# A change to a kernel

A Trainium2 kernel in raw Bass. Each change is traced through the code before it is run; then its result is given, and at the end why.

## The inputs

From the reference program:

~~~python
kernel_name = 'mk_xattn_ffn_d2_seqx_r4_a27e50'
~~~

The reference program's inputs, by name, type and shape:

~~~text
x: float32 [8, 256, 256]
ctx_1024: float32 [8, 256, 256]
mask_Bx1xSxS2_bf1: bool [8, 1, 256, 256]
L0_xattn_Wq: float32 [256, 256]
L0_xattn_bq: float32 [256]
L0_xattn_Wk: float32 [256, 256]
L0_xattn_bk: float32 [256]
L0_xattn_Wv: float32 [256, 256]
L0_xattn_bv: float32 [256]
L0_xattn_Wo: float32 [256, 256]
L0_xattn_bo: float32 [256]
L0_ffn_gate_w: float32 [256, 8]
L0_ffn_w1: float32 [8, 256, 1024]
L0_ffn_w2: float32 [8, 1024, 256]
L1_xattn_wq: float32 [256, 256]
L1_xattn_bq: float32 [256]
L1_xattn_wk: float32 [256, 256]
L1_xattn_bk: float32 [256]
L1_xattn_wv: float32 [256, 256]
L1_xattn_bv: float32 [256]
L1_xattn_wo: float32 [256, 256]
L1_xattn_bo: float32 [256]
L1_xattn_time_decay: float32 []
L1_ffn_wq: float32 [256, 256]
L1_ffn_bq: float32 [256]
L1_ffn_wk: float32 [256, 256]
L1_ffn_bk: float32 [256]
L1_ffn_wv: float32 [256, 256]
L1_ffn_bv: float32 [256]
L1_ffn_wo: float32 [256, 256]
L1_ffn_bo: float32 [256]
L1_ffn_ln1_g: float32 [256]
L1_ffn_ln1_b: float32 [256]
L1_ffn_ln2_g: float32 [256]
L1_ffn_ln2_b: float32 [256]
L1_ffn_wr: float32 [256, 8]
L1_ffn_w1: float32 [8, 256, 1024]
L1_ffn_b1: float32 [8, 1024]
L1_ffn_w2: float32 [8, 1024, 256]
L1_ffn_b2: float32 [8, 256]
~~~

## The kernel

This version passes the check below. Parts that the changes do not touch are left out, as marked.

~~~python
import concourse.bass as bass
from concourse import mybir
from contextlib import ExitStack
F32 = mybir.dt.float32
BF16 = mybir.dt.bfloat16
U8 = mybir.dt.uint8
U32 = mybir.dt.uint32
ALU = mybir.AluOpType
ACT = mybir.ActivationFunctionType
AX = mybir.AxisListType
P = 128
NB = 8
T = 256
C = 256
TT = T // P
CT = C // P
NH = 16
HD = C // NH
NE = 8
FF = 1024
FT = FF // P
CAP0 = 64
SLOT = 512
ST = SLOT // P
NT = NB * TT
# ... lines 26 to 31 stand in the diff
ROUTE_STEPS = PICK_STEPS + 5 + 6 + 4
# ... lines 33 to 35 left out
Q_TERM = [0, 0, 1, 0, 2, 1]
# ... lines 37 to 43 stand in the diff
NCF = _at
def wait(eng, sem, value):
    if isinstance(value, int) and value <= 0:
        return
    eng.wait_ge(sem, value)
def alone(eng):
    eng.nop(nofuse=True)
class Steps:
    def __init__(self, eng, sem, base):
        self.eng, self.sem, self.base, self.k = eng, sem, base, 0
    def step(self, ins, by=1):
        ins.then_inc(self.sem, by)
        self.k += by
    def settle(self):
        self.eng.wait_ge(self.sem, self.base + self.k)
class Turn:
    def __init__(self, m, par, phase=0):
        self.m, self.par, self.phase = m, par, phase
        self.n = 2 * m + par
    def next(self, k=1):
        q = self.par + k
        return Turn(self.m + q // 2, q % 2, self.phase)
    def batch(self, layer):
        return self.n - NB * layer
    def done(self, ahead):
        k = self.n + ahead
        if isinstance(k, int):
            k = min(max(k, NB * self.phase), NB if self.phase == 0 else 3 * NB)
        return k
# ... lines 73 to 103 left out
def routed(layer, n):
    return n if layer == 0 else n - NB
# ... lines 106 to 116 stand in the diff
            return ctx.enter_context(nc.sbuf_tensor(name, shape, dt))
        def sem(name):
            return ctx.enter_context(nc.semaphore(name))
        Xall = sb("Xall", [P, NT, C])
        XNall = sb("XNall", [P, NT, C])
        XINT = sb("XINT", [P, CT * NE * SLOT])
        YALL = sb("YALL", [P, NB * (NE // 2) * C])
        STK = sb("STK", [P, 2 * 2 * NH * T], BF16)
        WREG = sb("WREG", [P, 2 * (CT * FF + FT * C)])
# ... lines 126 to 128 left out
        QS = [stk[:, r, 0] for r in range(2)]
        KS = [stk[:, r, 1] for r in range(2)]
# ... lines 131 to 134 left out
        def carve(region, start, *shape, dt=F32):
            size = 1
            for s in shape:
                size *= s
            v = region[:, start:start + (size if dt == F32 else size // (2 if dt == BF16 else 4))]
            if dt != F32:
                v = v.bitcast(dt)
            names = "abcdef"[:len(shape)]
            if len(shape) > 1:
                kw = {names[i]: shape[i] for i in range(1, len(shape))}
                v = v.rearrange(f"p ({' '.join(names)}) -> p {' '.join(names)}", **kw)
            return v
        CTX = [carve(WREG, 512 * r, CT, T) for r in range(2)]
# ... lines 148 to 153 stand in the diff
        XRS = carve(WREG, 7168, TT, C)
        OQ = carve(WREG, 7680, 2, T)
        MASKU = [carve(YALL, 256 * r, 2, TT, T, dt=U8) for r in range(2)]
        BMK = [carve(YALL, 512 + 512 * r, 2, TT, T, dt=BF16) for r in range(2)]
        GSEL = [carve(YALL, 2048 * (1 + r), TT, NE, CAP0) for r in range(2)]
        XST = [carve(YALL, 6144 + 512 * r, TT, C) for r in range(2)]
# ... lines 160 to 166 stand in the diff
        CHOSEN = carve(YALL, 7680, T)[0:NB * NE]
        POS = carve(YALL, 7936, T)[0:NB * NE]
# ... lines 169 to 179 left out
        LOC = carve(XINT, 5376, 2, NT, NE)
# ... lines 181 to 194 stand in the diff
        ONES = sb("ONES", [P, P])
        POWH = sb("POWH", [P, TT])
        def cst(name):
# ... lines 198 to 207 stand in the diff
        NMT = sb("NMT", [NPART * NH, T], BF16)
# ... lines 209 to 225 left out
        PS = [ctx.enter_context(nc.psum_tensor(f"PS{i}", [P, 512], F32)) for i in range(2)]
        PTT = [ctx.enter_context(nc.psum_tensor(f"PTT{i}", [P, 2, 512], F32)) for i in range(2)]
        PO = ctx.enter_context(nc.psum_tensor("PO", [P, 512], F32))
        PM = ctx.enter_context(nc.psum_tensor("PM", [P, 512], F32))
        nm_bf = PO[:, :].bitcast(BF16)[0:NPART * NH, 2 * T:3 * T]
        s_const = sem("const_loaded")
        s_x0 = sem("x_first_loaded")
        s_x = sem("x_loaded")
        s_w = [sem(f"attn_weights_loaded{i}") for i in range(3)]
        s_ctx = [sem(f"ctx_loaded{r}") for r in range(2)]
        s_msk = [sem(f"mask_loaded{r}") for r in range(2)]
# ... lines 237 to 241 left out
        g_mask = sem("mask_converted")
        g_rstd = sem("rstd_ready")
        g_copy = sem("router_input_kept")
# ... lines 245 to 251 stand in the diff
        v_lnr = sem("router_norm_step")
        v_xn = sem("attn_input_ready")
        v_xr = sem("router_input_ready")
# ... lines 255 to 259 left out
        v_res = sem("residual_added")
        a_split = sem("parts_rounded")
        a_exp = sem("probs_ready")
        p_a = sem("projection_written")
        p_s = sem("scores_written")
# ... lines 265 to 267 left out
        p_wo = sem("attn_out_ready")
# ... lines 269 to 275 stand in the diff
        v_gsel = sem("gather_matrix_ready")
# ... lines 277 to 287 left out
        s_lnp = sem("norm_params_loaded")
# ... lines 289 to 295 left out
        v_out = sem("output_rows_ready")
# ... lines 297 to 305 stand in the diff
            step(base, 0, False)
# ... lines 307 to 317 left out
        def _(sp):
            def held(sem, value):
                wait(sp, sem, value)
                alone(sp)
# ... lines 322 to 327 stand in the diff
                r = layer % 2
                sp.dma_start(WQKV[r][:, :, :, :], wqkv[layer].rearrange("w (a p) c -> p w a c", p=P)).then_inc(s_w[layer], 16)
# ... lines 330 to 335 stand in the diff
                if lc is not None:
                    held(v_nmt, t.n + 1)
                    sp.dma_start(QS[t.par][KSTK:KSTK + NPART, :, :], NMT[:, :]).then_inc(s_nml[t.par], 16)
# ... lines 339 to 344 left out
                if lp == 1:
                    held(v_wct, z.n - NB)
                    b = z.batch(1)
                    for dst, src in ((BPOS, posd), (BPRB, prbd)):
                        v = src.rearrange("(b i h) t -> b h i t", b=NB, h=2)
                        for half in range(2):
                            sp.dma_start(dst[half * 64:half * 64 + 64, :, :], v[b, half].partition_broadcast(64)).then_inc(s_bc, 16)
                if lp == 1 and isinstance(z.n, int) and z.n == NB + 1:
# ... lines 353 to 359 stand in the diff
                        for dst, w, term in ((QS, 0, Q_TERM), (KS, 1, K_TERM)):
                            sp.dma_start(dst[q.par][j * HD:(j + 1) * HD, :, :], QKP[term[j]][:, w, :, :]).then_inc(s_stk[q.par], 16)
# ... lines 362 to 370 stand in the diff
            def load_expert(e, m, par, layer):
                held(p_y, ST * (2 * m + par - 1))
                sp.dma_start(W1[par], w1[layer, e].rearrange("(a p) f -> p a f", p=P)).then_inc(s_ew[par], 16)
                sp.dma_start(W2[par], w2[layer, e].rearrange("(f p) c -> p f c", p=P)).then_inc(s_ew[par], 16)
# ... lines 375 to 377 left out
            sp.dma_start(posd, POS).then_inc(s_rows, 16)
            sp.dma_start(prbd, PTK).then_inc(s_rows, 16)
            with sp.Fori(1, NE // 2) as m:
                load_expert(2 * m, m, 0, 0)
# ... lines 382 to 387 stand in the diff
            half = NE // 2
# ... lines 389 to 419 left out
        def _(pool):
            nc.gpsimd.memset(ONES[:, :], 1.0).then_inc(g_const, 1)
            nc.gpsimd.memset(POWH[:, :], -0.5).then_inc(g_const, 1)
            def rstd(sem_ve, value):
                pool.wait_ge(sem_ve, value)
                nc.gpsimd.tensor_tensor(RSTD[:, :], VE[:, :], POWH[:, :], ALU.pow).then_inc(g_rstd, 1)
            pool.wait_ge(g_const, 2)
# ... lines 427 to 450 stand in the diff
                    convert_mask(q, 1)
# ... lines 452 to 457 stand in the diff
                for i in range(NT):
                    nc.gpsimd.indirect_dma_start(
                        out=zbuf, out_offset=bass.IndirectOffsetOnAxis(ap=IDX[0][:, k, i:i + 1], axis=0),
                        in_=XNall[:, i, :], in_offset=None, bounds_check=NE * SLOT - 1, oob_is_err=False).then_inc(s_scat, 16)
# ... lines 462 to 470 left out
        def _(act):
            def body(t, lp, la, ls, lc, lo):
# ... lines 473 to 489 stand in the diff
                    act.wait_ge(p_a, 4 * q.n + 3)
# ... lines 491 to 548 left out
            def step(layer):
                def go(m, par, last):
                    q = Turn(m, par)
                    if not last:
                        hidden(q.next().m, q.next().par, layer)
                        if layer == 1 and not (isinstance(m, int) and m > NE // 2 and par == 0):
                            turned(q.next(2).m, q.next(2).par)
                return go
# ... lines 557 to 560 left out
            def first():
# ... lines 562 to 566 left out
        def _(dve):
# ... lines 568 to 571 left out
                c.step(nc.vector.memset(VA[r][:, :, :, :], 0.0))
# ... lines 573 to 579 stand in the diff
            c.settle()
# ... lines 581 to 586 left out
            c.step(nc.vector.tensor_scalar(TDP[:, 0:3], TDB[:, :], -1.0, None, ALU.mult))
# ... lines 588 to 595 stand in the diff
            def norm_begin(src, sem, base):
                s = Steps(dve, sem, base)
                alone(dve)
                for a in range(TT):
                    s.step(nc.vector.bn_stats(STATS[:, a, :], src(a)))
                s.settle()
                alone(dve)
                for a in range(TT):
                    s.step(nc.vector.bn_aggr(MV[:, a, :], STATS[:, a, :]))
# ... lines 605 to 622 stand in the diff
                    return (2 * t.n + 2, t.n + NB + 3, 3 * t.n - 19)[lo]
                p = t.done(3)
                return p + max(0, p - 2 * NB) + (min(max(t.n - 1, 0), NB) if t.phase == 0 else NB + max(0, t.n - 1 - 2 * NB))
            def body(t, lp, la, ls, lc, lo):
                lr = routes(lo)
                z, q, y = t.next(3), t.next(2), t.next(-1)
                r = None if la is None else la % 2
                before = t.done(2) + 16 * t.done(1)
                powers = powers_before(t, lo)
                first = isinstance(t.n, int)
# ... lines 633 to 651 left out
                def turn_group(g):
                    dve.wait_ge(p_pv, 8 * t.n + 2 * g + 2)
                    if g == 0:
                        wait(dve, v_ot, HEAD_STEPS * t.n)
                    elif g == 2:
                        dve.wait_ge(v_ot, HEAD_STEPS * t.n + 5)
                    nc.vector.transpose(OQ[:, g % 2, :], PO[:, 0:T]).then_inc(v_ot, 1)
# ... lines 659 to 672 stand in the diff
                    dve.wait_ge(p_nm, t.n + 1)
# ... lines 674 to 682 stand in the diff
                        nc.vector.tensor_tensor(xv, xv, pv, ALU.add).then_inc(v_res, 1)
# ... lines 684 to 702 stand in the diff
                    b = y.batch(lr)
# ... lines 704 to 710 stand in the diff
                    nc.vector.scalar_tensor_tensor(WCT[z.par].rearrange("p i t -> p (i t)"), BPOS.rearrange("p i t -> p (i t)"),
                                                   cst("slot"), BPRB.rearrange("p i t -> p (i t)"),
                                                   ALU.is_equal, ALU.mult).then_inc(v_wct, 1)
                scores(1)
                if lc is not None:
                    turn_group(0)
# ... lines 717 to 727 stand in the diff
                    normalise(t, 0)
                if lp == 1:
                    dve.wait_ge(p_comb, z.n - NB + 1)
                    xv = Xall[:, bass.ts(z.batch(1), TT), :]
# ... lines 732 to 759 stand in the diff
                    nc.vector.tensor_copy(LOG[:, bass.ts(b, TT), :],
                                          PM[:, 0:TT * NE].rearrange("p (a e) -> p a e", a=TT)).then_inc(v_log, 1)
# ... lines 762 to 769 stand in the diff
                    nc.vector.tensor_tensor(
# ... lines 771 to 821 left out
            def expert_out(layer):
                def go(m, par, last):
                    e = 2 * m + par
                    for st in range(ST):
                        bk = (PS[0], PS[1], PO, PM)[st]
# ... lines 827 to 837 left out
                return go
# ... lines 839 to 845 stand in the diff
            s = Steps(dve, v_rt, 0)
# ... lines 847 to 858 left out
                s.step(nc.vector.tensor_tensor(EQ, EQ, cst("rev").unsqueeze(1).to_broadcast([P, NT, NE]), ALU.mult))
# ... lines 860 to 918 left out
# ... lines 919 to 925 stand in the diff
                if w == 0:
                    pe.wait_ge(a_bank, 3 * q.n + 1)
                    src = XNT
                elif la < 2:
                    pe.wait_ge(s_ctx[q.par], 16 * (q.m + 1))
                    src = CTX[q.par]
                else:
                    src = XNT
                bk = PS[1 - w]
# ... lines 935 to 939 left out
            def values(q, la):
                kv = XNT if la == 2 else CTX[q.par]
                for tk in range(TT):
                    for a in range(CT):
# ... lines 944 to 964 stand in the diff
                    if k < 2 and projected is not None:
# ... lines 966 to 986 stand in the diff
                if pr % 2 == 0:
                    wait(pe, v_ot, HEAD_STEPS * t.n + (-3, 1, 2, 6)[pr // 2])
# ... lines 989 to 994 left out
            def body(t, lp, la, ls, lc, lo):
                lr = routes(lo)
                z, q, y = t.next(3), t.next(2), t.next(-1)
                before = t.done(2) + 16 * t.done(1)
# ... lines 999 to 1006 stand in the diff
# ... lines 1007 to 1018 left out
                if la is not None:
                    project(q, la, 1)
# ... lines 1021 to 1029 stand in the diff
                    shifted(t, lc, 0)
                    for pr in range(NH // 2):
# ... lines 1032 to 1038 stand in the diff
                        if pr == 3 and lr is not None:
                            router_turn(y, lr)
                        if pr == 5 and lr is not None:
                            router_logits(y, lr)
# ... lines 1043 to 1049 stand in the diff
                        router_turn(y, lr)
# ... lines 1051 to 1059 left out
                elif lr is not None:
# ... lines 1061 to 1067 stand in the diff
                        ins = nc.tensor.transpose(PM[:, ct * T + a * P:ct * T + (a + 1) * P], XRS[:, a, ct * P:(ct + 1) * P], ident)
# ... lines 1069 to 1140 left out
            def step(layer):
                def go(m, par, last):
                    q = Turn(m, par)
                    if not last:
                        hidden(q.next().m, q.next().par, layer)
                    for st in range(ST):
                        outputs(m, par, layer, st)
                        if st == 2 and layer == 1 and not last and not (isinstance(m, int) and m > NE // 2 and par == 0):
                            turn_inputs(q.next(2).m, q.next(2).par)
                return go
# ... lines 1151 to 1156 left out
            def first():
# ... lines 1158 to 1161 left out
def layout(inputs):
    import numpy as np
    a = {k: np.asarray(v) for k, v in inputs.items()}
# ... lines 1165 to 1181 stand in the diff
    p = np.arange(P)
    def put(name, value):
        cf[:, CF[name][0]:CF[name][1]] = value
# ... lines 1185 to 1187 left out
    put("slot", (p % CAP0)[:, None])
# ... lines 1189 to 1203 stand in the diff
        "w2": c(np.stack([a["L0_ffn_w2"], a["L1_ffn_w2"]])), "b2": c(a["L1_ffn_b2"]),
    }
def kernel(**inputs):
# ... lines 1207 to 1210 left out
    args = [nc.dram_tensor(f"in_{n}", v.shape, mybir.dt.from_np(v.dtype), kind="ExternalInput").ap() for n, v in arrays.items()]
    args.append(nc.dram_tensor("out_0", (NB, T, C), F32, kind="ExternalOutput").ap())
# ... lines 1213 to 1215 left out
~~~

## The check

Each version is built for the chip and then run in the instruction-level simulator with its race detector on. The run must end, and the outputs must be finite and agree with the reference within bounds. A version can fail by a data race, a semaphore race, a deadlock, NaN or inf, wrong values, a read of memory that it has not written, or a refusal by the build. The simulator fills memory that was never written with NaN and refuses most reads of bytes that still belong to an earlier tile. The race detector takes semaphore waits and drains, with what follows from them, as order. Queue order serves between TensorE's matmuls and transposes, except in the row-tile case below; on another engine it does not order a compute instruction's write after an earlier compute instruction's read, whatever the distance. It also counts as data races, when nothing orders them, two engines on one PSUM bank and 32-partition quadrant, reads included; two matmuls from different row tiles of one tiling mode into one bank and quadrant; and two Pool instructions in which different Q7 cores both read or both write the same 16 partitions, the cores being counted from each operand's start partition. A wait on an engine's compute instruction covers its earlier compute instructions. Most reads of SBUF or PSUM bytes last written under another tensor's name are refused, padding included.

## Change 1, to the kernel above

~~~diff
--- before.py
+++ after.py
@@ -26,6 +26,8 @@
 TERMS = 6
 KSTK = TERMS * HD
 NPART = 3
+KDEC = 2 * NPART
+PAIRS = NH // 8
 TOPK_STEPS = 6 + 2 * (CAP0 // 8) + 4
 PICK_STEPS = 5 + 5 + 6
 HEAD_STEPS = 2 * (2 + 3)
@@ -37,7 +39,7 @@
 K_TERM = [0, 1, 0, 2, 0, 1]
 CF = {}
 _at = 0
-for _name, _w in (("ident", P), ("tri", P), ("iota", CAP0), ("slot", 1), ("rev", NE), ("base", NE),
+for _name, _w in (("ident", P), ("tri", P), ("iota", CAP0), ("slot", 1), ("rev", NE), ("base", NE), ("part", NPART),
                   ("keep", 2 * NE * NT)):
     CF[_name] = (_at, _at + _w)
     _at += _w
@@ -106,11 +108,12 @@
 def routes(lo):
     return None if lo == 1 else lo
 def bass_two_layer_cross_attention_moe(
-    nc, x, ctxT, maskp, cf, cb, wqkv, wo, bqk, bv, gates, td, lnp, w1, b1, w2, b2, out,
+    nc, x, ctxT, maskp, cf, cb, cd, wqkv, wo, bo, bqk, bv, gates, td, lnp, w1, b1, w2, b2, out,
 ):
     posd = nc.dram_tensor("slot_of_token", [NB * NE, T], F32, kind="Internal").ap()
     prbd = nc.dram_tensor("prob_of_token", [NB * NE, T], F32, kind="Internal").ap()
     zbuf = nc.dram_tensor("expert_inputs", [NE * SLOT, C], F32, kind="Internal").ap()
+    decay_rows = nc.dram_tensor("decay_rows", [KDEC, 2, T], BF16, kind="Internal").ap()
     ybuf = nc.dram_tensor("expert_outputs", [NE * SLOT, C], F32, kind="Internal").ap()
     with ExitStack() as ctx:
         def sb(name, shape, dt=F32):
@@ -148,6 +151,8 @@
         BPOS = carve(WREG, 1024, NE // 2, T)
         BPRB = carve(WREG, 2048, NE // 2, T)
         WCT = [carve(WREG, 3072 + 1024 * r, NE // 2, T) for r in range(2)]
+        CD = carve(WREG, 3072, 2, 2, T, dt=BF16)
+        DROW = carve(WREG, 3584, 2, T, dt=BF16)
         XNT = carve(WREG, 5120, CT, T)
         QK32 = carve(WREG, 5632, 2, TT, T)
         XNS = carve(WREG, 6656, TT, C)
@@ -160,7 +165,9 @@
         LNP = carve(YALL, 0, 4, C)
         UALL = carve(XINT, 0, NT, C)
         PT = [carve(XINT, 4096 + 1024 * r, 2, TT, T) for r in range(2)]
-        OT = carve(XINT, 6144, 4, T)
+        OT = carve(XINT, 6144, PAIRS, T)
+        OC = carve(XINT, 6656, T // 32, 2, HD)
+        DECAY = carve(XINT, 7680, TT, T)
         XRT = carve(XINT, 7168, CT, T)
         PTK = carve(YALL, 7168, T)[0:NB * NE]
         WORK = carve(YALL, 7424, T)[0:NB * NE]
@@ -181,14 +188,15 @@
         TMP = carve(XINT, 5632, 2, NT, NE)
         GOT = [carve(XINT, 4096 * w, NT, C) for w in range(2)]
         WQKV = [sb(f"WQKV{r}", [P, 3, CT, C]) for r in range(2)]
-        WO = [sb(f"WO{r}", [P, 4, C]) for r in range(2)]
+        WO = [sb(f"WO{r}", [P, PAIRS, C]) for r in range(2)]
+        BO = [sb(f"BO{r}", [P, C]) for r in range(2)]
         BQK = [sb(f"BQK{r}", [P, 2, CT]) for r in range(2)]
         BQ4 = [sb(f"BQ4{r}", [P, CT]) for r in range(2)]
         BV = [sb(f"BV{r}", [P, C]) for r in range(2)]
         GATE = sb("GATE", [P, 2, CT, NE])
         TD = sb("TD", [P, 1])
         cfs = sb("cfs", [P, NCF])
-        cbs = sb("cbs", [P, P + TT * T], BF16)
+        cbs = sb("cbs", [P, P + TT * T + TT * P], BF16)
         TDI = sb("TDI", [P, NPART, P], BF16)
         TDP = sb("TDP", [P, NPART + 2])
         TDB = sb("TDB", [P, NPART], BF16)
@@ -198,10 +206,14 @@
             return cfs[:, CF[name][0]:CF[name][1]]
         ident, tri = cst("ident"), cst("tri")
         identb = cbs[:, 0:P]
-        dist = cbs[:, P:].rearrange("p (a t) -> p a t", a=TT)
+        dist = cbs[:, P:P + TT * T].rearrange("p (a t) -> p a t", a=TT)
+        corr = cbs[:, P + TT * T:].rearrange("p (a t) -> p a t", a=TT)
         QKP = [sb(f"QKP{i}", [P, 2, CT, T], BF16) for i in range(NPART)]
         VA = [sb(f"VA{r}", [P, TT, NH, 32]) for r in range(2)]
-        RS = sb("RS", [P, 2 * T // 32])
+        RS = sb("RS", [P, 2, T // 32])
+        JUNK = sb("JUNK", [P, TT, 2, T], BF16)
+        PSEL = sb("PSEL", [KDEC, 1])
+        TDP6 = sb("TDP6", [KDEC, NPART])
         MX = sb("MX", [P, TT, NH])
         NM = sb("NM", [P, 2, TT, NH])
         NMP = sb("NMP", [P, TT, NPART, NH], BF16)
@@ -245,7 +257,15 @@
         v_const = sem("dve_constants")
         v_bank = sem("score_bank_read_dve")
         a_bank = sem("score_bank_read_act")
-        v_split = sem("parts_subtracted")
+        g_split = sem("parts_subtracted")
+        g_aff = sem("scaled")
+        g_xn = sem("attn_input_scaled")
+        g_xr = sem("router_input_scaled")
+        g_bo = sem("output_bias_added")
+        g_base = sem("output_base_ready")
+        v_decay = sem("decay_rows_ready")
+        s_dec = sem("decay_rows_stored")
+        s_drow = sem("decay_rows_loaded")
         v_nm = sem("negmax_step")
         v_nmt = sem("negmax_rows_ready")
         v_lnp = sem("prep_norm_step")
@@ -269,7 +289,6 @@
         p_rt = sem("router_input_turned")
         p_log = sem("logits_ready")
         p_comb = sem("combine_ready")
-        v_base = sem("output_base_ready")
         v_topk = sem("topk_step")
         a_topk = sem("router_exp_ready")
         p_topk = sem("topk_turned")
@@ -297,9 +316,7 @@
         s_out = sem("output_stored")
         block = ctx.enter_context(nc.Block())
         def nln(layer, n):
-            return 5 * n if layer < 2 else 13 * n - (13 - 5) * 2 * NB
-        def nrt(k, layer):
-            return 5 * k if layer == 0 else 7 * k - 2 * NB
+            return 5 * n if layer < 2 else 11 * n - (11 - 5) * 2 * NB
         def expert_rounds(eng, first, step, layer):
             base = NE // 2 * layer
             first()
@@ -322,6 +339,7 @@
             sp.dma_start(Xall[:, 0:TT, :], x[0].rearrange("(a p) c -> p a c", p=P)).then_inc(s_x0, 16)
             sp.dma_start(cfs[:, :], cf).then_inc(s_const, 16)
             sp.dma_start(cbs[:, :], cb.bitcast(BF16)).then_inc(s_const, 16)
+            sp.dma_start(CD[0:KDEC], cd.bitcast(BF16)).then_inc(s_const, 16)
             sp.dma_start(TD[:, :], td.partition_broadcast(P)).then_inc(s_const, 16)
             sp.dma_start(GATE[:, :, :, :], gates.rearrange("l (a p) e -> p l a e", p=P)).then_inc(s_const, 16)
             def load_attn(layer):
@@ -330,6 +348,7 @@
                 sp.dma_start(BQK[r][:, :, :], bqk[layer]).then_inc(s_w[layer], 16)
                 sp.dma_start(BV[r][:, :], bv[layer].partition_broadcast(P)).then_inc(s_w[layer], 16)
                 sp.dma_start(WO[r][:, :, :], wo[layer]).then_inc(s_w[layer], 16)
+                sp.dma_start(BO[r][:, :], bo[layer].partition_broadcast(P)).then_inc(s_w[layer], 16)
             load_attn(0)
             def body(t, lp, la, ls, lc, lo):
                 z, q = t.next(3), t.next(2)
@@ -353,7 +372,7 @@
                     held(p_comb, 1)
                     sp.dma_start(LNP, lnp.partition_broadcast(P)).then_inc(s_lnp, 16)
                 if la is not None:
-                    held(v_split, 2 * (q.n + 1))
+                    held(g_split, 2 * (q.n + 1))
                     held(a_split, 2 * (q.n + 1))
                     held(p_st, 8 * (q.n - 1))
                     for j in range(TERMS):
@@ -362,9 +381,12 @@
             load_attn(1)
             for i in range(1, NB):
                 sp.dma_start(Xall[:, TT * i:TT * i + TT, :], x[i].rearrange("(a p) c -> p a c", p=P)).then_inc(s_x, 16)
+            held(v_decay, 1)
+            sp.dma_start(decay_rows, DROW[0:KDEC]).then_inc(s_dec, 16)
             attention_rounds_0(sp, body)
             sp.dma_start(zbuf.rearrange("(p k) c -> p k c", p=P), ZERO[:, :].unsqueeze(1).to_broadcast([P, NE * SLOT // P, C])).then_inc(s_zero, 16)
             held(p_wo, NB)
+            held(g_bo, NB)
             load_attn(2)
             held(g_copy, NB + 1)
             held(p_log, NB)
@@ -382,6 +404,11 @@
                 load_expert(2 * m + 1, m, 1, 0)
             held(s_rows, 32)
             held(p_y, ST * NE)
+            held(s_dec, 16)
+            for r in range(2):
+                for w, dst in ((0, QS), (1, KS)):
+                    sp.dma_start(dst[r][KSTK + NPART:KSTK + NPART + KDEC, :, :],
+                                 decay_rows[:, w].unsqueeze(1).to_broadcast([KDEC, NH, T])).then_inc(s_drow, 16)
             attention_rounds_12(sp, body)
             held(g_copy, 2 * NB + 1)
             held(p_log, 2 * NB)
@@ -427,24 +454,65 @@
             nc.gpsimd.memset(XNall[:, 0, 0:1], 0.0).then_inc(g_copy, 1)
             def convert_mask(q, which):
                 nc.gpsimd.tensor_scalar(BMK[q.par][:, which], MASKU[q.par][:, which], 1.0, BIG, ALU.subtract, ALU.mult).then_inc(g_mask, 1)
+            def affine(x, rows, before, done, count):
+                for i, op, sem in ((0, ALU.mult, g_aff), (1, ALU.add, done)):
+                    par = LNP[:, rows + i, :].unsqueeze(1).to_broadcast([P, TT, C])
+                    if i == 0:
+                        pool.wait_ge(*before)
+                    else:
+                        pool.wait_ge(g_aff, count + 1)
+                    nc.gpsimd.tensor_tensor(x, x, par, op).then_inc(sem, 1)
+            def affines_before(t):
+                if isinstance(t.n, int):
+                    return t.done(3) - 2 * NB + max(0, t.done(-1) - 2 * NB)
+                return 2 * t.n + 2 - 4 * NB
+            def add_output_bias(z, lp):
+                if isinstance(z.n, int) and z.n % NB == 0:
+                    pool.wait_ge(s_w[lp], 80)
+                if lp == 2:
+                    pool.wait_ge(v_xn, z.n + 1)
+                v = (UALL if lp == 2 else Xall)[:, bass.ts(z.batch(lp), TT), :]
+                if lp < 2:
+                    pool.wait_ge(v_xn, z.n + 1)
+                nc.gpsimd.tensor_tensor(v, v, BO[lp % 2][:, :].unsqueeze(1).to_broadcast([P, TT, C]), ALU.add).then_inc(g_bo, 1)
             def body(t, lp, la, ls, lc, lo):
                 lr = routes(lo)
-                z, q = t.next(3), t.next(2)
-                if la == 0:
-                    pool.wait_ge(s_msk[q.par], 16 * (q.m + 1))
-                    wait(pool, p_s, 16 * (q.n - 1))
-                    alone(pool)
-                    convert_mask(q, 0)
-                if lr is not None:
-                    y = t.next(-1)
-                    k = routed(lr, y.n)
-                    rstd(v_lnr, nrt(k, lr) + 5)
-                    pool.wait_ge(v_xr, k + 1)
-                    nc.gpsimd.tensor_copy(XNall[:, bass.ts(y.batch(lr), TT), :], XRS).then_inc(g_copy, 1)
-                if lp is not None:
+                z, q, y = t.next(3), t.next(2), t.next(-1)
+                aff = affines_before(t)
+                if lp in (0, 2):
                     rstd(v_lnp, nln(lp, z.n) + 5)
                     if lp == 2:
                         rstd(v_lnp, nln(lp, z.n) + 11)
+                        affine(XNS, 0, (v_xn, z.n + 1), g_xn, aff)
+                        aff = aff + 1
+                    add_output_bias(z, lp)
+                if la == 0:
+                    pool.wait_ge(s_msk[q.par], 16 * (q.m + 1))
+                    wait(pool, v_bank, t.done(2) + 16 * t.done(1))
+                    alone(pool)
+                    convert_mask(q, 0)
+                if la is not None:
+                    pool.wait_ge(a_split, 2 * q.n + 1)
+                    nc.gpsimd.tensor_tensor(QK32, QK32, QKP[0][:, :, :, :], ALU.subtract).then_inc(g_split, 1)
+                if lr is not None:
+                    k = routed(lr, y.n)
+                    rstd(v_lnr, 5 * k + 5)
+                if la is not None:
+                    pool.wait_ge(a_split, 2 * q.n + 2)
+                    nc.gpsimd.tensor_tensor(QKP[2][:, :, :, :], QK32, QKP[1][:, :, :, :], ALU.subtract).then_inc(g_split, 1)
+                if lr is not None:
+                    if lr == 2:
+                        affine(XRS, 2, (v_xr, k + 1), g_xr, aff)
+                        pool.wait_ge(g_xr, k + 1 - NB)
+                    else:
+                        pool.wait_ge(v_xr, k + 1)
+                    nc.gpsimd.tensor_copy(XNall[:, bass.ts(y.batch(lr), TT), :], XRS).then_inc(g_copy, 1)
+                if lo == 2:
+                    xv = Xall[:, bass.ts(y.batch(2), TT), :]
+                    nc.gpsimd.tensor_tensor(xv, xv, UALL[:, bass.ts(y.batch(2), TT), :], ALU.add).then_inc(g_base, 1)
+                if lp == 1:
+                    rstd(v_lnp, nln(lp, z.n) + 5)
+                    add_output_bias(z, lp)
                 if la == 0:
                     wait(pool, p_st, 8 * (q.n - 1))
                     alone(pool)
@@ -452,6 +520,7 @@
             attention_rounds_0(pool, body)
             attention_rounds_12(pool, body)
             pool.wait_ge(s_zero, 16)
+            pool.wait_ge(g_base, NB)
             pool.wait_ge(v_rt, ROUTE_STEPS)
             pool.wait_ge(g_copy, 2 * NB + 1)
             for k in range(2):
@@ -473,17 +542,17 @@
                 lr = routes(lo)
                 q = t.next(2)
                 def middle_parts():
-                    act.wait_ge(v_split, 2 * q.n + 1)
+                    act.wait_ge(g_split, 2 * q.n + 1)
                     nc.scalar.copy(QKP[1][:, :, :, :], QK32).then_inc(a_split, 1)
                 if la is not None:
                     r = la % 2
                     if isinstance(q.n, int) and q.n % NB == 0:
-                        act.wait_ge(v_const, 16 + q.n // NB)
-                        act.wait_ge(s_w[la], 64)
+                        act.wait_ge(v_const, 18 + q.n // NB)
+                        act.wait_ge(s_w[la], 80)
                     act.wait_ge(p_a, 4 * q.n + 1)
                     nc.scalar.copy(XNT.rearrange("p a t -> p (a t)"), PS[0][:, :]).then_inc(a_bank, 1)
                     act.wait_ge(p_a, 4 * q.n + 2)
-                    wait(act, v_split, 2 * q.n)
+                    wait(act, g_split, 2 * q.n)
                     for c in range(CT):
                         ins = nc.scalar.activation(QK32[:, 0, c, :], PS[1][:, c * T:(c + 1) * T], ACT.Identity, bias=BQ4[r][:, c:c + 1], scale=0.25)
                     ins.then_inc(a_bank, 1)
@@ -573,7 +642,7 @@
             c.settle()
             for r in range(2):
                 c.step(nc.vector.memset(VA[r][:, :, :, 0:1], 1.0))
-            dve.wait_ge(s_const, 64)
+            dve.wait_ge(s_const, 80)
             c.step(nc.vector.tensor_copy(TDB[:, 0:1], TD[:, :]))
             c.settle()
             c.step(nc.vector.tensor_tensor(TDP[:, 3:4], TD[:, :], TDB[:, 0:1], ALU.subtract))
@@ -588,8 +657,14 @@
             c.settle()
             for i in range(NPART):
                 c.step(nc.vector.tensor_scalar(TDI[:, i, :], identb, TDP[:, i:i + 1], None, ALU.mult))
+            part = CF["part"][0]
+            c.step(nc.vector.tensor_tensor(TDP6[:, :], TDP[0:KDEC, 0:NPART], cfs[0:KDEC, part:part + NPART], ALU.mult))
+            c.settle()
+            c.step(nc.vector.tensor_reduce(PSEL[:, :], TDP6[:, :], AX.X, ALU.add))
+            c.settle()
+            nc.vector.scalar_tensor_tensor(DROW[0:KDEC], CD[0:KDEC, 0], PSEL[:, :], CD[0:KDEC, 1], ALU.mult, ALU.add).then_inc(v_decay, 1)
             def quarter_bias(layer):
-                dve.wait_ge(s_w[layer], 64)
+                dve.wait_ge(s_w[layer], 80)
                 c.step(nc.vector.tensor_scalar(BQ4[layer % 2][:, :], BQK[layer % 2][:, 0, :], 0.25, None, ALU.mult))
                 c.settle()
             quarter_bias(0)
@@ -605,18 +680,14 @@
                 s.settle()
                 s.step(nc.vector.tensor_scalar(VE[:, :], MV[:, :, 1], EPS, None, ALU.add))
                 return s
-            def norm_end(dst, src, s, powers, done, affine):
+            def norm_end(dst, src, s, powers, done):
                 dve.wait_ge(g_rstd, powers)
                 for a in range(TT):
                     ins = nc.vector.tensor_scalar(dst[:, a, :], src(a), MV[:, a, 0:1], RSTD[:, a:a + 1], ALU.subtract, ALU.mult)
-                if affine is not None or done is None:
+                if done is None:
                     s.step(ins)
                     s.settle()
-                if affine is not None:
-                    s.step(nc.vector.tensor_tensor(dst, dst, LNP[:, affine, :].unsqueeze(1).to_broadcast([P, TT, C]), ALU.mult))
-                    s.settle()
-                    ins = nc.vector.tensor_tensor(dst, dst, LNP[:, affine + 1, :].unsqueeze(1).to_broadcast([P, TT, C]), ALU.add)
-                if done is not None:
+                else:
                     ins.then_inc(done, 1)
             def powers_before(t, lo):
                 if not isinstance(t.n, int):
@@ -659,14 +730,15 @@
                 def normalise(u, pair):
                     s = Steps(dve, v_ot, HEAD_STEPS * u.n + 5 * pair + 2)
                     s.settle()
-                    blocks = OQ.rearrange("p i (b d) -> p (i b) d", d=32)
-                    s.step(nc.vector.reciprocal(RS[:, :], blocks[:, :, 0]))
+                    blocks = OQ.rearrange("p i (b d) -> p i b d", d=32)
+                    s.step(nc.vector.reciprocal(RS[:, :, :], blocks[:, :, :, 0]))
                     s.settle()
-                    s.step(nc.vector.tensor_tensor(blocks, blocks, RS[:, :].unsqueeze(2).to_broadcast([P, 2 * T // 32, 32]), ALU.mult))
+                    s.step(nc.vector.tensor_tensor(OC.rearrange("p b i d -> p i b d"), blocks[:, :, :, 1:1 + HD],
+                                                   RS[:, :, :].unsqueeze(3).to_broadcast([P, 2, T // 32, HD]), ALU.mult))
                     s.settle()
                     if pair == 0:
                         wait(dve, p_wo, u.n)
-                    s.step(nc.vector.transpose(OT[:, 2 * pair:2 * pair + 2, :].rearrange("p i t -> p (i t)"), OQ.rearrange("p i t -> p (i t)")))
+                    s.step(nc.vector.transpose(OT[:, pair, :], OC.rearrange("p b i d -> p (b i d)")))
                 if lo is not None:
                     normalise(y, 1)
                 if lc is not None:
@@ -674,9 +746,31 @@
                     if not (first and t.n == 0):
                         dve.wait_ge(s_nml[y.par], 16 * (y.m + 1))
                     nc.vector.tensor_copy(NMT[:, :], nm_bf).then_inc(v_nmt, 1)
+                def prepared_rows(a):
+                    return Xall[:, z.batch(lp) * TT + a, :]
+                if lp in (0, 2):
+                    if lp == 0:
+                        dve.wait_ge(s_x0 if first and z.n == 0 else s_x, 16 if first and z.n == 0 else 112)
+                    else:
+                        dve.wait_ge(v_res, z.n - NB + 1)
+                        if first and z.n == 2 * NB:
+                            dve.wait_ge(s_lnp, 16)
+                    st = norm_begin(prepared_rows, v_lnp, nln(lp, z.n))
+                    if lp == 0:
+                        wait(dve, p_a, 4 * (z.n - 1) + 1)
+                        norm_end(XNS, prepared_rows, st, powers + 1, v_xn)
+                        powers = powers + 1
+                    else:
+                        norm_end(UALL[:, bass.ts(z.batch(lp), TT), :], prepared_rows, st, powers + 1, None)
+                        urows = lambda a: UALL[:, z.batch(lp) * TT + a, :]
+                        st = norm_begin(urows, v_lnp, nln(lp, z.n) + 6)
+                        dve.wait_ge(p_a, 4 * (z.n - 1) + 1)
+                        norm_end(XNS, urows, st, powers + 2, v_xn)
+                        powers = powers + 2
                 if lo is not None:
                     b = y.batch(lo)
                     dve.wait_ge(p_wo, t.n)
+                    dve.wait_ge(g_bo, t.n)
                     xv = Xall[:, bass.ts(b, TT), :]
                     pv = PM[:, :].rearrange("p (a c) -> p a c", a=TT)
                     if lo < 2:
@@ -684,19 +778,25 @@
                     else:
                         uv = UALL[:, bass.ts(b, TT), :]
                         nc.vector.tensor_tensor(uv, uv, pv, ALU.add).then_inc(v_res, 1)
-                        dve.wait_ge(v_res, t.n)
-                        nc.vector.tensor_tensor(xv, xv, uv, ALU.add).then_inc(v_base, 1)
-                if la is not None:
-                    dve.wait_ge(a_split, 2 * q.n + 1)
-                    nc.vector.tensor_tensor(QK32, QK32, QKP[0][:, :, :, :], ALU.subtract).then_inc(v_split, 1)
                 def scores(hp):
                     if ls is None:
                         return
+                    if hp == 0 and ls == 0:
+                        dve.wait_ge(g_mask, 2 * t.next().n + 1)
                     for a in range(TT):
                         k = 2 * hp + a
                         dve.wait_ge(p_s, 16 * t.next().n + k + 1)
-                        nc.vector.tensor_reduce(MX[:, a, 2 * hp:2 * hp + 2],
-                                                PS[(k + 1) % 2][:, :].rearrange("p (h k) -> p h k", h=2), AX.X, ALU.max).then_inc(v_bank, 1)
+                        bank = PS[(k + 1) % 2][:, :].rearrange("p (h k) -> p h k", h=2)
+                        if ls == 2:
+                            ins = nc.vector.tensor_reduce(MX[:, a, 2 * hp:2 * hp + 2], bank, AX.X, ALU.max)
+                        else:
+                            wait(dve, v_bank, before + max(k - 1, 0))
+                            alone(dve)
+                            for h in range(2):
+                                ins = nc.vector.tensor_tensor_reduce(
+                                    out=JUNK[:, a, h], in0=bank[:, h, :], in1=BMK[t.next().par][:, 0, a, :] if ls == 0 else DECAY[:, a, :],
+                                    scale=1.0, scalar=-3e38, op0=ALU.add, op1=ALU.max, accum_out=MX[:, a, 2 * hp + h:2 * hp + h + 1])
+                        ins.then_inc(v_bank, 1)
                 scores(0)
                 if lr is not None:
                     k = routed(lr, y.n)
@@ -704,7 +804,7 @@
                     dve.wait_ge(v_res, t.n)
                     src = Xall if lr == 0 else UALL
                     rows = lambda a: src[:, b * TT + a, :]
-                    st = norm_begin(rows, v_lnr, nrt(k, lr))
+                    st = norm_begin(rows, v_lnr, 5 * k)
                 if lp == 1:
                     dve.wait_ge(s_bc, 64 * (z.n - NB + 1))
                     wait(dve, p_comb, z.n - NB - 1)
@@ -717,11 +817,8 @@
                 if lr is not None:
                     dve.wait_ge(g_copy, k + 1)
                     powers = powers + 1
-                    norm_end(XRS, rows, st, powers, v_xr, 2 if lr == 2 else None)
+                    norm_end(XRS, rows, st, powers, v_xr)
                 scores(2)
-                if la is not None:
-                    dve.wait_ge(a_split, 2 * q.n + 2)
-                    nc.vector.tensor_tensor(QKP[2][:, :, :, :], QK32, QKP[1][:, :, :, :], ALU.subtract).then_inc(v_split, 1)
                 scores(3)
                 if lc is not None:
                     turn_group(1)
@@ -732,28 +829,14 @@
                     nc.vector.tensor_tensor(xv, xv, PM[:, :].rearrange("p (a c) -> p a c", a=TT), ALU.add).then_inc(v_comb, 1)
                     dve.wait_ge(v_comb, z.n - NB + 1)
                 scores(4)
-                if lp is not None:
-                    zb = z.batch(lp)
-                    if lp == 0:
-                        dve.wait_ge(s_x0 if first and z.n == 0 else s_x, 16 if first and z.n == 0 else 112)
-                    if lp == 2:
-                        dve.wait_ge(v_res, z.n - NB + 1)
-                        if first and z.n == 2 * NB:
-                            dve.wait_ge(s_lnp, 16)
-                    zrows = lambda a: Xall[:, zb * TT + a, :]
-                    st = norm_begin(zrows, v_lnp, nln(lp, z.n))
+                if lp == 1:
+                    st = norm_begin(prepared_rows, v_lnp, nln(lp, z.n))
                 scores(5)
                 if lc is not None:
                     turn_group(2)
-                if lp is not None:
-                    wait(dve, p_a, 4 * (z.n - 1) + 1)
-                    powers = powers + 1
-                    if lp < 2:
-                        norm_end(XNS, zrows, st, powers, v_xn, None)
-                    else:
-                        norm_end(UALL[:, bass.ts(zb, TT), :], zrows, st, powers, None, None)
-                        urows = lambda a: UALL[:, zb * TT + a, :]
-                        st = norm_begin(urows, v_lnp, nln(lp, z.n) + 6)
+                if lp == 1:
+                    dve.wait_ge(p_a, 4 * (z.n - 1) + 1)
+                    norm_end(XNS, prepared_rows, st, powers + 1, v_xn)
                 scores(6)
                 if lr is not None:
                     dve.wait_ge(p_log, k + 1)
@@ -762,8 +845,6 @@
                 scores(7)
                 if lc is not None:
                     turn_group(3)
-                if lp == 2:
-                    norm_end(XNS, urows, st, powers + 1, v_xn, 0)
                 if la is not None:
                     dve.wait_ge(p_a, 4 * q.n + 4)
                     wait(dve, p_pv, 8 * (q.n - 1))
@@ -839,7 +920,9 @@
             dve.wait_ge(s_rows, 32)
             expert_rounds(dve, lambda: None, expert_out(0), 0)
             for r in range(2):
-                nc.vector.memset(KS[r][KSTK:KSTK + 32, :, :], 1.0)
+                nc.vector.memset(KS[r][KSTK:KSTK + NPART, :, :], 1.0)
+            nc.vector.tensor_scalar(DECAY, dist, TD[:, :], -1.0, ALU.mult, ALU.mult).then_inc(v_decay, 1)
+            dve.wait_ge(v_decay, 2)
             attention_rounds_12(dve, body)
             dve.wait_ge(v_log, 2 * NB)
             dve.wait_ge(p_wo, 3 * NB)
@@ -919,7 +1002,7 @@
         @block.tensor
         def _(pe):
             mm = nc.tensor.matmul
-            pe.wait_ge(s_const, 64)
+            pe.wait_ge(s_const, 80)
             pe.wait_ge(v_const, 15)
             def project(q, la, w):
                 r = la % 2
@@ -944,21 +1027,9 @@
                         ins = mm(PS[1][:, tk * C:(tk + 1) * C], kv[:, a, tk * P:(tk + 1) * P], WQKV[la % 2][:, 2, a, :],
                                  start=(a == 0), stop=(a == CT - 1))
                 ins.then_inc(p_a, 1)
-            def bias(outv, layer, par, which, tile):
-                if which == 0:
-                    rhs = (BMK[par][:, 0, tile, :] if layer == 0 else dist[:, tile, :]).unsqueeze(1).to_broadcast([P, 2, T])
-                else:
-                    rhs = BMK[par][:, 1] if layer == 0 else dist
-                if layer == 0:
-                    mm(outv, identb, rhs, start=True, stop=True, skip_group_check=True)
-                elif layer == 1:
-                    for i in range(NPART):
-                        mm(outv, TDI[:, i, :], rhs, start=(i == 0), stop=True, skip_group_check=True)
-            def scores(q, la, hp, before, projected):
+            def scores(q, hp, before, projected):
                 if hp == 0:
                     pe.wait_ge(s_stk[q.par], 192 * (q.m + 1))
-                    if la == 0:
-                        pe.wait_ge(g_mask, 2 * q.n + 1)
                 for a in range(TT):
                     k = 2 * hp + a
                     bk = PS[(k + 1) % 2]
@@ -966,21 +1037,30 @@
                         pe.wait_ge(a_bank, projected + 2 + k)
                     else:
                         pe.wait_ge(v_bank, before + max(k - 1, 0))
-                    bias(bk[:, :].rearrange("p (h k) -> p h k", h=2), la, q.par, 0, a)
                     for h in range(2):
                         ins = mm(bk[:, h * T:(h + 1) * T], QS[q.par][0:KSTK, 2 * hp + h, a * P:(a + 1) * P],
-                                 KS[q.par][0:KSTK, 2 * hp + h, :], start=(la == 2), stop=True, skip_group_check=True)
+                                 KS[q.par][0:KSTK, 2 * hp + h, :], start=True, stop=True)
                     ins.then_inc(p_s, 1)
             def shifted(t, lc, pr):
                 if pr == 0 and lc == 0:
                     pe.wait_ge(g_mask, 2 * (t.n + 1))
+                if pr == 0 and lc == 1 and isinstance(t.n, int):
+                    pe.wait_ge(s_drow, 64)
+                rows = KSTK + NPART + (KDEC if lc == 1 else 0)
                 wait(pe, a_exp, 8 * t.n + pr - 1)
                 for h in range(2):
-                    bk = PTT[pr % 2][:, h, :].rearrange("p (a t) -> p a t", a=TT)
-                    bias(bk, lc, t.par, 1, None)
+                    flat = PTT[pr % 2][:, h, :]
+                    bk = flat.rearrange("p (a t) -> p a t", a=TT)
+                    if lc == 0:
+                        mm(bk, identb, BMK[t.par][:, 1], start=True, stop=True, skip_group_check=True)
                     for a in range(TT):
-                        ins = mm(bk[:, a, :], KS[t.par][0:KSTK + NPART, 2 * pr + h, a * P:(a + 1) * P],
-                                 QS[t.par][0:KSTK + NPART, 2 * pr + h, :], start=(lc == 2), stop=True, skip_group_check=True)
+                        ins = mm(bk[:, a, :], KS[t.par][0:rows, 2 * pr + h, a * P:(a + 1) * P],
+                                 QS[t.par][0:rows, 2 * pr + h, :],
+                                 start=(lc == 2 or (lc == 1 and a == 0)), stop=True, skip_group_check=True)
+                    if lc == 1:
+                        for i in range(NPART):
+                            ins = mm(flat.rearrange("p (x t) -> p x t", t=P)[:, 0:4:3, :], TDI[:, i, :], corr,
+                                     start=False, stop=True, skip_group_check=True)
                 ins.then_inc(p_st, 1)
             def weigh(t, pr):
                 pe.wait_ge(a_exp, 8 * t.n + pr + 1)
@@ -999,8 +1079,11 @@
                 projected = None if la is None else 3 * q.n
                 if la is not None:
                     if isinstance(q.n, int) and q.n % NB == 0 and q.n < 2 * NB:
-                        pe.wait_ge(s_w[la], 64)
-                    pe.wait_ge(v_xn, q.n + 1)
+                        pe.wait_ge(s_w[la], 80)
+                    if la == 2:
+                        pe.wait_ge(g_xn, q.n - 2 * NB + 1)
+                    else:
+                        pe.wait_ge(v_xn, q.n + 1)
                     wait(pe, v_bank, before)
                     wait(pe, a_bank, projected)
                     alone(pe)
@@ -1021,9 +1104,9 @@
                 if lo is not None:
                     pe.wait_ge(v_ot, HEAD_STEPS * t.n)
                     for a in range(TT):
-                        for i in range(4):
+                        for i in range(PAIRS):
                             ins = mm(PM[:, a * C:(a + 1) * C], OT[:, i, a * P:(a + 1) * P], WO[lo % 2][:, i, :],
-                                     start=(i == 0), stop=(i == 3))
+                                     start=(i == 0), stop=(i == PAIRS - 1))
                     ins.then_inc(p_wo, 1)
                 if lc is not None:
                     pe.wait_ge(s_nml[t.par], 16 * (t.m + 1))
@@ -1032,7 +1115,7 @@
                         if pr + 1 < NH // 2:
                             shifted(t, lc, pr + 1)
                         if ls is not None:
-                            scores(t.next(), ls, pr, before, projected)
+                            scores(t.next(), pr, before, projected)
                         weigh(t, pr)
                         if pr == 2 and lp == 1:
                             combine(z, t, lo)
@@ -1043,7 +1126,7 @@
                 else:
                     for hp in range(8):
                         if ls is not None:
-                            scores(t.next(), ls, hp, before, projected)
+                            scores(t.next(), hp, before, projected)
                         if hp == 2 and lp == 1:
                             combine(z, t, lo)
                     if lr is not None:
@@ -1061,7 +1144,10 @@
                     pe.wait_ge(v_log, routed(lr, y.n) + 1)
             def router_turn(z, layer):
                 k = routed(layer, z.n)
-                pe.wait_ge(v_xr, k + 1)
+                if layer == 2:
+                    pe.wait_ge(g_xr, k + 1 - NB)
+                else:
+                    pe.wait_ge(v_xr, k + 1)
                 pe.wait_ge(v_res, z.n + 1)
                 for ct in range(CT):
                     for a in range(TT):
@@ -1165,17 +1251,15 @@
     f32 = np.float32
     def heads(w):
         return w.reshape(*w.shape[:-1], NH // 2, CT, HD).swapaxes(-3, -2).swapaxes(-2, -1).reshape(w.shape)
-    w3, wo, bqk, bv = [], [], [], []
+    w3, wo, bos, bqk, bv = [], [], [], [], []
     for wq, wk, wv, w_o, bq, bk, b_v, bo in (
         [a[f"L0_xattn_{n}"] for n in ("Wq", "Wk", "Wv", "Wo", "bq", "bk", "bv", "bo")],
         [a[f"L1_xattn_{n}"].T for n in ("wq", "wk", "wv", "wo", "bq", "bk", "bv", "bo")],
         [a[f"L1_ffn_{n}"] for n in ("wq", "wk", "wv", "wo", "bq", "bk", "bv", "bo")],
     ):
         w3.append(np.stack([heads(wq), heads(wk), wv]))
-        rows = np.zeros((4, 4, 32, C), f32)
-        rows[:, :, 1:1 + HD] = w_o.reshape(4, 4, HD, C)
-        rows[0, 0, 0] = bo
-        wo.append(rows.reshape(4, P, C).swapaxes(0, 1))
+        wo.append(w_o.reshape(PAIRS, 2, 4, HD, C).transpose(2, 1, 3, 0, 4).reshape(P, PAIRS, C))
+        bos.append(bo)
         bqk.append(np.stack([heads(bq).reshape(CT, P), heads(bk).reshape(CT, P)]).transpose(2, 0, 1))
         bv.append(b_v)
     cf = np.zeros((P, NCF), f32)
@@ -1189,15 +1273,26 @@
     put("rev", NE - np.arange(NE)[None, :])
     put("base", SLOT * np.arange(NE)[None, :])
     put("keep", (np.arange(2 * NE * NT) % NT != 0)[None, :])
+    put("part", p[:, None] % NPART == np.arange(NPART)[None, :])
+    place = np.arange(T) - P
+    s = np.where(place < 0, -1, 1)
+    cd = np.zeros((KDEC, 2, 2, T), f32)
+    cd[:NPART, 1, 0] = s * place
+    cd[:NPART, 0, 1] = 1
+    cd[NPART:, 0, 0] = -s
+    cd[NPART:, 1, 1] = place
+    d = np.arange(P)[None, :] - np.arange(P)[:, None]
+    corr = np.concatenate([abs(d) + d, abs(d) - d], 1)
     k = np.arange(T)
     dist = np.abs((k[:, None] - k[None, :]).reshape(TT, P, T)).transpose(1, 0, 2).reshape(P, TT * T)
-    cb = (np.concatenate([np.eye(P), dist], 1).astype(f32).view(np.uint32) >> 16).astype(np.uint16)
+    bf16 = lambda v: (v.astype(f32).view(np.uint32) >> 16).astype(np.uint16)
+    cb = bf16(np.concatenate([np.eye(P), dist, corr], 1))
     mask = a["mask_Bx1xSxS2_bf1"].reshape(NB, T, T)
     mask = np.stack([mask, mask.swapaxes(1, 2)], 1).view(np.uint8)
     c = np.ascontiguousarray
     return {
-        "x": c(a["x"]), "ctxT": c(a["ctx_1024"].swapaxes(1, 2)), "maskp": c(mask), "cf": cf, "cb": cb,
-        "wqkv": c(np.stack(w3)), "wo": c(np.stack(wo)), "bqk": c(np.stack(bqk)), "bv": c(np.stack(bv)),
+        "x": c(a["x"]), "ctxT": c(a["ctx_1024"].swapaxes(1, 2)), "maskp": c(mask), "cf": cf, "cb": cb, "cd": bf16(cd),
+        "wqkv": c(np.stack(w3)), "wo": c(np.stack(wo)), "bo": c(np.stack(bos)), "bqk": c(np.stack(bqk)), "bv": c(np.stack(bv)),
         "gates": c(np.stack([a["L0_ffn_gate_w"], a["L1_ffn_wr"]])), "td": c(a["L1_xattn_time_decay"].reshape(1)),
         "lnp": c(np.stack([a[f"L1_ffn_ln{i}_{n}"] for i in (1, 2) for n in "gb"])),
         "w1": c(np.stack([a["L0_ffn_w1"], a["L1_ffn_w1"]])), "b1": c(a["L1_ffn_b1"].reshape(NE, FT, P).swapaxes(1, 2)),
~~~

### Trace

1. The diff, in its order.
- Constants `KDEC` = 6 and `PAIRS` = 2; `cf` gains `part`.
- DRAM `decay_rows`. `CD` is WREG 3072..3584 and `DROW` is WREG 3584..3840. `OT` shrinks to XINT 6144..6656, `OC` is 6656..6912 and `DECAY` is 7680..8192.
- `WO` is halved; `BO`, `JUNK`, `PSEL`, `TDP6` and a `corr` part of `cbs` are new.
- `v_split` becomes `g_split`; new semaphores include `g_aff`, `g_xn`, `g_xr`, `g_bo`, `g_base`, `v_decay`, `s_dec`, `s_drow`.
- SP: loads `cd` and `bo`, stores `DROW`, later loads the rows into QS/KS.
- Pool: takes the affines, the splits, the output bias and the base sum.
- DVE: early norm, `tensor_tensor_reduce` scores, packed heads, `DECAY`.
- PE: no bias matmul in scores; decay through 6 more rows plus `corr`.
- Layout: `wo`, `bo`, `cd`, `corr`.

2. Constant counts. `s_const` now has 5 DMAs, hence 80. `load_attn` has 5, hence 80. `v_const` was 16 after `quarter_bias(0)`; two steps (TDP6, PSEL) make 18, matching `18 + q.n // NB`. PE's 15 still covers the TDI steps, which precede them.

3. Is the decay algebra right? Rows 0-2: Q holds `s*place` = |q'|, K holds PSEL = -td_i. Rows 3-5: Q holds +td_i*s, K holds k'. The sum is -td*s*(q'-k'). With key and query in different tiles this is -td*|q'-k'|. In tile 0 (s=-1) the missing part is |d|+d, in tile 1 it is |d|-d, which is `corr`. The view `[:, 0:4:3, :]` picks columns 0..127 and 384..511, the two same-tile blocks. Values up to 254 and even are exact in bf16. The numbers agree.

4. Written bits in `shifted` for layer 1. The a=0 matmul has start=True and clears the bank; a=1 has start=False on clear bits and overwrites; `corr` then accumulates. The Trainium skill's page on PSUM gives this per-column overwrite when the bit is clear. Sound.

5. Packed heads. OQ block column 0 is the sum and 1..16 are values. OC block b holds (i, d), 32 wide; transposed, partition = 32g+16i+d. `wo` is reshaped (pair, i, g, d) and transposed to (g, i, d, pair). They match. `v_ot` still counts 2+3 per pair, and pair 1's first settle (10u+7) covers pair 0's transpose, so OC reuse is ordered.

6. JUNK reuse. Step k writes `JUNK[:, a]` last written at k-2; the wait `before + max(k - 1, 0)` covers k-2. For k=5 it asks before+4, meaning steps 0..3. Closed. One input is in PSUM and one in SBUF, which VectorE allows.

7. BMK half 0: DVE now reads it. `g_mask` 2(t+1)+1 is the first conversion of unit t+1. Pool rewrites the same parity for t+2 after `v_bank` t.done(2)+16*t.done(1), which counts all 16 score reads of unit t. Ordered.

8. Norm counts. Layer 2 uses 5+1+5 = 11, and 11*16-96 = 80 = 5*16. Pool waits at +5 and +11; DVE's `powers` order (prepare first for lp 0 and 2, router first for lp 1) equals Pool's. `g_aff` at t=23: 8 + 6 = 14 earlier calls, the formula's value.

9. Pool chains. Split 2 reads QK32 after `a_split` 2q+2, which follows `g_split` 2q+1. Overwriting QKP[2] needs the earlier stack DMA to be over; ACT's own overwrite of QKP[0] needs the same, and its wait stands in left-out lines. `g_base` follows `v_xr`, which follows `v_res`. Bias: `g_bo` t.n equals y.n+1, and `held(g_bo, NB)` guards the BO[0] reload.

10. Could Pool close a cycle? For lr == 2, PE's `router_turn` needs `g_xr`, behind Pool's wait for `a_split` 2q+2. `shifted(4)` is already issued before the turn at pr 3, so ACT can proceed through exp 4. The place of `middle_parts()` is left out; no cycle is visible.

11. QS/KS rows 99..104. The loads follow `held(p_y, ST * NE)` and `held(s_dec, 16)`; four DMAs give 64, the value PE awaits. DVE's memset now covers only rows 96..98, so it no longer meets them. DRAM read-after-write is closed by `held(s_dec, 16)`.

12. DECAY: written after `expert_out(0)`, followed by `dve.wait_ge(v_decay, 2)`. XRT ends at 7680, so nothing attentional overlaps it.

13. DROW's lifetime. DVE writes it, SP does `held(v_decay, 1)` and `sp.dma_start(decay_rows, DROW[0:KDEC]).then_inc(s_dec, 16)`, a DMA that reads WREG 3584..3840 on partitions 0..5. What overwrites these bytes next? WREG has 2*(2*1024 + 8*256) = 8192 words, exactly two W1 and two W2 buffers. Their carve lines are left out, but that size has the expert weights filling the region. So a `load_expert` DMA for layer 0 writes over 3584..3840.

14. Is that write ordered after the read? `load_expert` waits only `held(p_y, ST * (2 * m + par - 1))`. `s_dec` is a new name, so every wait on it would be in the diff, and the only one is `held(s_dec, 16)`, placed after the expert loop. No other engine waits on it. `v_decay` shows that DROW was written, not that it was read. Does the shared SP queue help? The Trainium skill's DMA page says that completion is not FIFO per issuing engine and that the completion semaphore is the order an author has. The code itself treats loads so, with `s_x` awaited at its full 112. Many rounds lie between in time, but no wait does.

15. CD beside it is read by DVE before `v_decay`, which SP awaits, so its overwrite is ordered. The exposure is DROW alone.

16. Ranking: arithmetic, counts and written bits hold. The fault left is the DMA read of DROW against the layer-0 expert weight DMA over the same WREG bytes, unordered on every schedule. It rests on the region's size for the carve and on same-queue DMAs counting as unordered. The forecast is a data race.

Verdict before the run: it fails with a data race (chance of passing: 36 in 100).

### Result

The version passed the check.

## Why change 1 passed

A near version failed with a data race:

~~~text
RaceCondition: Single-core race (core 0)
WRITE(JUNK) without proper synchronization with prior op WRITE(JUNK) which is DVE instruction #43, but this WRITE is only synchronized with DVE instructions through #40.
Prior Instruction I-3229 : DVE TENSOR_TENSOR_REDUCE_ADD_MAX out=[dt.bfloat16@JUNK_set:[[256, 128], [1, 256]], dt.float32@MX_set:[[32, 128], [1, 1]]] in=[dt.float32@PS1_set:[[512, 128], [1, 256]], dt.bfloat16@YALL_set+1024:[[16384, 128], [1, 256]], -300000000000000000000000000000000000000, 1] isa_opcode=174 verify=True op_name=TENSOR_TENSOR_REDUCE_ADD_MAX rd1_en=True subdim=0 shape=CustomDveShape.TTSS imm2=0.0 row=1 perf_max=0 stateful=False 
[cut]
~~~

From that version to this one (the hunks that bear on the fault; 4 others are left out):

~~~diff
--- before.py
+++ after.py
@@ -212,5 +212,5 @@
         VA = [sb(f"VA{r}", [P, TT, NH, 32]) for r in range(2)]
         RS = sb("RS", [P, 2, T // 32])
-        JUNK = sb("JUNK", [P, T], BF16)
+        JUNK = sb("JUNK", [P, TT, 2, T], BF16)
         PSEL = sb("PSEL", [KDEC, 1])
         TDP6 = sb("TDP6", [KDEC, NPART])
@@ -793,8 +791,9 @@
                             ins = nc.vector.tensor_reduce(MX[:, a, 2 * hp:2 * hp + 2], bank, AX.X, ALU.max)
                         else:
+                            wait(dve, v_bank, before + max(k - 1, 0))
                             alone(dve)
                             for h in range(2):
                                 ins = nc.vector.tensor_tensor_reduce(
-                                    out=JUNK[:, :], in0=bank[:, h, :], in1=BMK[t.next().par][:, 0, a, :] if ls == 0 else DECAY[:, a, :],
+                                    out=JUNK[:, a, h], in0=bank[:, h, :], in1=BMK[t.next().par][:, 0, a, :] if ls == 0 else DECAY[:, a, :],
                                     scale=1.0, scalar=-3e38, op0=ALU.add, op1=ALU.max, accum_out=MX[:, a, 2 * hp + h:2 * hp + h + 1])
                         ins.then_inc(v_bank, 1)
~~~

The easiest place to break is the scratch output of the new `tensor_tensor_reduce`. Each score step issues two of them with no wait between, and VectorE queue order does not order two writes for the detector (the check takes semaphore waits and drains as order and exempts only TensorE; the message shows it for two writes).

The near version gave all of them `JUNK[:, :]`. Its message names a prior write reading `PS1` and the first mask tile and writing the first `MX` column: step 0, h = 0. The conflicting write is likely h = 1 of that step, synchronized only through #40 while the prior write is #43.

Here `out=JUNK[:, a, h]` gives the four writes of two consecutive steps separate bytes. Reuse comes at step k from step k-2, and `wait(dve, v_bank, before + max(k - 1, 0))` covers steps 0 to k-2. For k = 0 and 1 it asks `before`, which covers the previous unit's 16 steps. The increment sits on h = 1, and a wait on it covers the earlier h = 0. For k of 2 or more, PE's own wait on the same value, followed by `p_s`, already gives this order. The separate slots are therefore the decisive part, and the DVE wait states the order directly. The slots without the wait were not run.

The trace in hindsight. Step 14 went wrong: "Many rounds lie between in time, but no wait does." It looked only for waits on `s_dec` and applied the Trainium skill's DMA completion rule to the detector.

The check says a wait on an engine's compute instruction covers its earlier compute instructions; it says nothing of DMAs. Later SP DMAs are waited on: PE does `pe.wait_ge(s_stk[q.par], 192 * (q.m + 1))`, and SP then does `held(p_wo, NB)` before any expert load. That chain likely orders the `DROW` store for the checker; the pass shows no report but does not name the reason. The skill's DMA page says completion is not FIFO per issuing engine, since a later DMA on fewer SDMA engines says nothing about an earlier one's other engines, and it names the DMA's own completion semaphore as the order to rely on. Whether this chain holds on a chip was not run. Step 16's "unordered on every schedule" was too strong.

Step 6 reached the right line but treated only reuse across steps. It never asked about h = 0 against h = 1 within one step, which the near version failed on and the `h` index closes.

To carry over. When VectorE instructions gain a throwaway output, compare every pair of writes to it, those inside one step first: each needs its own bytes, or a semaphore wait or an explicit drain between them. When forecasting a detector's verdict on DMA reuse, look also for waits on later DMAs of the same queue that use no fewer SDMA engines, and judge the chip separately by the DMA page.
